# A change to a kernel

A Trainium2 kernel in raw Bass. Each change is traced through the code before it is run; then its result is given, and at the end why.

## The inputs

The reference program's inputs, by name, type and shape:

~~~text
L0_attn_x: float32 [16, 256, 128]
L0_attn_ddlerp_w: float32 [128, 128]
L0_attn_mix_r: float32 [128]
L0_attn_mix_k: float32 [128]
L0_attn_mix_v: float32 [128]
L0_attn_mix_g: float32 [128]
L0_attn_mix_w: float32 [128]
L0_attn_r_w: float32 [128, 128]
L0_attn_k_w: float32 [128, 128]
L0_attn_v_w: float32 [128, 128]
L0_attn_g_w: float32 [128, 128]
L0_attn_w_w: float32 [128, 128]
L0_attn_out_w: float32 [128, 128]
L0_attn_gn_weight: float32 [128]
L0_attn_gn_bias: float32 [128]
L0_ffn_w_gate: float32 [352, 128]
L0_ffn_w_up: float32 [352, 128]
L0_ffn_w_down: float32 [128, 352]
L0_c: float32 [16, 128]
L0_wmod: float32 [128, 768]
L1_attn_W_in: float32 [128, 512]
L1_attn_b_in: float32 [512]
L1_attn_conv_w: float32 [256, 1, 4]
L1_attn_conv_b: float32 [256]
L1_attn_W_bc: float32 [256, 512]
L1_attn_b_bc: float32 [512]
L1_attn_log_decay: float32 [256]
L1_attn_W_out: float32 [256, 128]
L1_attn_b_out: float32 [128]
L1_ffn_gate_w: float32 [128, 32]
L1_ffn_shared_gate_w: float32 [128, 256]
L1_ffn_shared_up_w: float32 [128, 256]
L1_ffn_shared_down_w: float32 [256, 128]
L1_ffn_routed_gate_w: float32 [32, 128, 256]
L1_ffn_routed_up_w: float32 [32, 128, 256]
L1_ffn_routed_down_w: float32 [32, 256, 128]
L1_c: float32 [16, 128]
L1_wmod: float32 [128, 768]
~~~

## The kernel

This version passes the check below. Parts that the changes do not touch are left out, as marked.

~~~python
from contextlib import ExitStack, contextmanager
import concourse.bass as bass
from concourse import mybir
F32 = mybir.dt.float32
I32 = mybir.dt.int32
U32 = mybir.dt.uint32
BF16 = mybir.dt.bfloat16
F32R = mybir.dt.float32r
ALU = mybir.AluOpType
ACT = mybir.ActivationFunctionType
AX = mybir.AxisListType
P = 128
B, T, D = 16, 256, 128
NTOK = B * T
BLK = 512
SEQS = BLK // T
TILES = BLK // P
NB = NTOK // BLK
# ... lines 19 to 35 left out
FI = 256
NSLOT = NTILE + E
SA, CA, GA, SB_, CB, GB = range(6)
MAGIC = 2.0 ** 23
def blocks(eng, body, n=NB):
    with eng.Fori(0, n // 2 - 1) as i:
        for u in (0, 1):
            body(i * 2 + u, u, i, True)
    body(n - 2, 0, n // 2 - 1, True)
    body(n - 1, 1, n // 2 - 1, False)
def lagged(eng, main, tail):
    main(0, 0, 0, 2, 0)
    main(1, 1, 0, 2, 1)
    with eng.Fori(0, NB // 2 - 2) as i:
        main(i * 2 + 2, 0, i + 1, 2, 2)
        main(i * 2 + 3, 1, i + 1, 2, 2)
    main(NB - 2, 0, NB // 2 - 1, 1, 2)
    main(NB - 1, 1, NB // 2 - 1, 0, 2)
    tail(NB - 1, 1, NB // 2 - 1)
# ... lines 55 to 61 left out
def blk(j):
    return bass.ds(j * BLK, BLK)
# ... lines 64 to 81 left out
class Norm:
# ... lines 83 to 103 left out
    def setup_act(self, act):
        act.sem_inc(self.s_h, 1)
    def dve_stats(self, dve, j, u):
        for k in range(TILES):
            last = dve.bn_stats(self.stats[:, u, k, :], self.tokens(u, k))
        last.then_inc(self.s_stats, 1)
        dve.wait_ge(self.s_stats, j + 1)
        dve.sem_inc(self.s_seen, 1)
        for k in range(TILES):
            last = dve.bn_aggr(self.mv[:, u, k, :], self.stats[:, u, k, :])
        last.then_inc(self.s_mean, 1)
        dve.wait_ge(self.s_mean, j + 1)
        dve.tensor_scalar(self.ve[:, u, :], self.mv[:, u, :, 1], LN_EPS, None, ALU.add).then_inc(self.s_ve, 1)
# ... lines 117 to 119 left out
    def dve_normalise(self, dve, j, u):
        dve.wait_ge(self.s_rstd, j + 1)
        for k in range(TILES):
            last = dve.tensor_scalar(self.xhat[:, u, k * P:(k + 1) * P], self.tokens(u, k),
                                     self.mv[:, u, k, 0:1], self.rstd[:, u, k:k + 1],
                                     ALU.subtract, ALU.mult)
        last.then_inc(self.s_xhat, 1)
    def pe_turn(self, pe, ident, j, u):
        pe.wait_ge(self.s_xhat, j + 1)
        pe.wait_ge(self.s_h, j + 1)
        for k in range(TILES):
            last = pe.transpose(self.bank[:, k * P:(k + 1) * P], self.xhat[:, u, k * P:(k + 1) * P], ident[:])
        last.then_inc(self.s_turned, 1)
    def act_modulate(self, act, j, u, out):
        act.wait_ge(self.s_turned, j + 1)
        for s in range(SEQS):
            col = j * SEQS + s
            last = act.activation(out(s), self.bank[:, s * T:(s + 1) * T], ACT.Identity,
                                  bias=self.mod[:, self.shift, bass.ds(col, 1)],
                                  scale=self.mod[:, self.scale, bass.ds(col, 1)])
        last.then_inc(self.s_h, 1)
    def h_ready(self, eng, j):
        eng.wait_ge(self.s_h, j + 2)
class Quantise:
# ... lines 144 to 150 left out
    def largest(self, dve, src, s_done, start=0, width=None):
        width = width or src.shape[-1]
        am = self.am[:, start // QBLK:(start + width) // QBLK]
        dve.tensor_reduce(am, self.by_block(src), AX.X, ALU.max, apply_absolute_value=True).then_inc(s_done, 1)
# ... lines 155 to 164 left out
    def rounded(self, eng, chain, base, s_done, between=None):
        eng.tensor_tensor(self.xn, self.xn, self.ex, ALU.add).then_inc(chain, 1)
# ... lines 167 to 182 left out
def setup(nc, a, k, bank, empty, sorted_rows):
    with ExitStack() as ctx:
        sb = lambda n, s, dt=F32: ctx.enter_context(nc.sbuf_tensor("s0_" + n, s, dt))
# ... lines 186 to 207 left out
        with nc.Block() as block:
# ... lines 209 to 249 left out
            def _(act):
# ... lines 251 to 261 left out
                act.dma_start(k["w_bc"][:], a["L1_attn_W_bc"].rearrange("(c p) n -> p c n", p=P)).then_inc(s_l1, 16)
                act.dma_start(k["w_out"][:], a["L1_attn_W_out"].rearrange("(c p) n -> p c n", p=P)).then_inc(s_l1, 16)
# ... lines 264 to 268 left out
                act.activation(conds[:], cond[:], ACT.Silu).then_inc(s_silu, 1)
# ... lines 270 to 310 left out
                c.link(dve.tensor_reduce(e8[:], k["ident"][:].rearrange("p (h v) -> p v h", v=DH), AX.X, ALU.add))
# ... lines 312 to 323 left out
                c.link(dve.tensor_scalar(k["w_out"][:], k["w_out"][:], 0.5, None, ALU.mult))
# ... lines 325 to 328 left out
            def _(pe):
                pe.wait_ge(s_ident, 1)
                pe.wait_ge(s_silu, 1)
                pe.transpose(bank[2][:, 0:2 * B], conds[:], k["ident"][0:2 * B, 0:2 * B]).then_inc(s_condp, 1)
# ... lines 333 to 340 left out
                for m in range(7):
                    pe.transpose(bank[m // 4][:, (m % 4) * P:(m % 4 + 1) * P], raw[:, m, :], k["ident"][:]).then_inc(s_rawp, 1)
                pe.wait_ge(s_ffq, 1)
                for m in range(2):
                    for n, (o, w) in enumerate(FFC):
                        pe.transpose(bank[4 + m][:, o:o + w], ffq[0:w, (3 * m + n) * P:(3 * m + n + 1) * P],
                                     k["ident"][0:w, 0:w]).then_inc(s_ffp, 1)
                for n, (o, w) in enumerate(FFC):
                    pe.transpose(bank[6][0:w, n * P:(n + 1) * P], ffq[:, 6 * P + o:6 * P + o + w], k["ident"][:]).then_inc(s_ffp, 1)
def attention0_in(nc, a, k, bank, out):
# ... lines 351 to 353 left out
    with ExitStack() as ctx:
        sb = lambda n, s, dt=F32: ctx.enter_context(nc.sbuf_tensor("s1_" + n, s, dt))
# ... lines 356 to 361 left out
        norm = Norm(nc, sb, sem, "n", bank[0], k["mod"][0], SA, CA, lambda u, t: x[:, u, t, :])
# ... lines 363 to 369 left out
        before = lambda u: hp[:, u, :, 0:T]
        bias = k["vec"]
        with nc.Block() as block:
# ... lines 373 to 377 left out
            def _(pool):
                pool.sem_inc(s_dec, 1)
# ... lines 380 to 382 left out
                def body(j, u, i, more):
                    if more:
                        norm.pool_rstd(pool, j + 1, 1 - u)
                    pool.wait_ge(s_p, j + 1)
                    pool.tensor_tensor(seqs(qq[:]), before(u), seqs(pp[:]), ALU.add).then_inc(s_q, 1)
                    pool.wait_ge(s_sw, j + 1)
                    pool.tensor_tensor(out[WW][:, blk(j)], sw[:], decay0[:].to_broadcast([P, BLK]), ALU.mult).then_inc(s_dec, 1)
# ... lines 390 to 393 left out
            def _(dve):
                dve.memset(hp[:, :, :, 0:1], 0.0).then_inc(s_pad, 1)
                dve.sem_inc(s_gate, 1)
# ... lines 397 to 400 left out
                def body(j, u, i, more):
# ... lines 402 to 415 left out
                    for n, (what, _) in enumerate(order):
                        col = (0, 1, 2, 3, 4)[what]
                        dve.scalar_tensor_tensor(out=mixed[:, n, :], in0=d2[:], scalar=bias[:, col:col + 1], in1=qq[:],
                                                 op0=ALU.mult, op1=ALU.add).then_inc(s_mix, 1)
                        if n == 3:
                            dve.wait_ge(s_kept, j * n5 + n5 + 3)
                            dve.tensor_tensor(out[GG][:, blk(j)], bank[2 + 2][:], sg[:], ALU.mult).then_inc(s_gate, 1)
                blocks(dve, body)
            @block.scalar
            def _(act):
                norm.setup_act(act)
                act.sem_inc(s_tanh, 1)
                act.sem_inc(s_kept, n5)
# ... lines 429 to 431 left out
                def body(j, u, i, more):
# ... lines 433 to 438 left out
                    for n, (what, _) in enumerate(order):
                        act.wait_ge(s_pr, j * n5 + n + 1)
                        if what == WW:
# ... lines 442 to 444 left out
                            act.sem_inc(s_sw, 1)
                        elif what == GG:
                            act.activation(sg[:], bank[2 + n][:], ACT.Sigmoid).then_inc(s_kept, 1)
                        else:
                            act.activation(out[what][:, blk(j)], bank[2 + n][:], ACT.Copy).then_inc(s_kept, 1)
                blocks(act, body)
            @block.tensor
            def _(pe):
                pe.wait_ge(s_pad, 1)
                norm.pe_turn(pe, k["ident"], 0, 0)
                def body(j, u, i, more):
                    norm.h_ready(pe, j)
                    pe.wait_ge(s_tanh, j + 1)
                    pe.matmul(bank[1][:], k["w0"][:, 0, :], before(u), start=True, stop=True).then_inc(s_ddp, 1)
                    if more:
                        norm.pe_turn(pe, k["ident"], j + 1, 1 - u)
                    for n, (what, place) in enumerate(order):
                        pe.wait_ge(s_mix, j * n5 + n + 1)
                        pe.wait_ge(s_kept, j * n5 + n + 1)
                        if what == GG:
                            pe.wait_ge(s_gate, j + 1)
                        pe.matmul(bank[2 + n][:], k["w0"][:, place, :], mixed[:, n, :], start=True, stop=True).then_inc(s_pr, 1)
                blocks(pe, body)
def attention0_out(nc, a, k, bank, inp, X):
    RR, KK, VV, GG, WW = range(5)
    with ExitStack() as ctx:
        sb = lambda n, s, dt=F32: ctx.enter_context(nc.sbuf_tensor("s2_" + n, s, dt))
# ... lines 472 to 474 left out
        kv, st = (sb(n, [P, 2, BLK]) for n in ("kv", "state"))
# ... lines 476 to 483 left out
        s_o, s_sq, s_var, s_ln, s_r0, s_sqr, s_newton, s_factor, s_rstd, s_t1, s_y = (sem(n) for n in (
            "centred_sum", "square_ready", "variance", "log_ready", "rstd_guess", "guess_set", "newton_error",
            "newton_factor", "rstd_ready", "normed", "gated"))
        s_op, s_xt, s_xT, s_X, s_eps = (sem(n) for n in ("out_product", "x_turned", "xT_ready", "residual_done", "eps_set"))
# ... lines 488 to 490 left out
        with nc.Block() as block:
# ... lines 492 to 496 left out
            def _(pool):
# ... lines 498 to 500 left out
                def lower_parts(j, u):
                    for n, what in enumerate((VV, RR)):
                        pool.wait_ge(s_upper, j * 2 + n + 1)
                        pool.tensor_tensor(lower[:, u, n, :], inp[what][:, blk(j)], upper[:, u, n, :].bitcast(F32), ALU.subtract).then_inc(s_lower, 1)
                def add_pair(j, q):
                    pool.wait_ge(s_prod, j * DH + 2 * q + 4)
                    pool.wait_ge(s_o, j * NSUM + q + 1)
                    pool.tensor_tensor(pair[:, q, :], prod[:, 2 * q % 4, :], prod[:, 2 * q % 4 + 1, :], ALU.add).then_inc(s_pair, 1)
# ... lines 509 to 514 left out
                def main(j, u, i, more, behind):
                    if more:
                        lower_parts(j + 1, 1 - u)
                    add_pair(j, 0)
                    if behind:
                        newton(j - 1)
                    for q in range(1, NPAIR):
                        add_pair(j, q)
# ... lines 523 to 525 left out
            def _(pe):
# ... lines 527 to 546 left out
                def tail_turn(j, u, i):
                    pe.wait_ge(s_x[u], (i + 1) * 16)
                    pe.wait_ge(s_X, j + 1)
# ... lines 550 to 556 left out
                def tail_out(j):
                    pe.wait_ge(s_xT, j + 2)
                    pe.wait_ge(s_y, j + 1)
                    pe.matmul(bank[XB][:], k["w0"][:, 6, :], y[:], start=True, stop=True).then_inc(s_op, 1)
                def main(j, u, i, more, behind):
# ... lines 562 to 587 left out
                pe.sem_inc(s_o, NSUM)
# ... lines 589 to 592 left out
            def _(dve):
                dve.sem_inc(s_kv, 2)
                dve.sem_inc(s_st, 2)
                dve.sem_inc(s_prod, 2)
                dve.sem_inc(s_pair, NPAIR)
                dve.sem_inc(s_t1, 2)
                dve.sem_inc(s_X, 1)
                def upper_parts(j, u):
                    for n, what in enumerate((VV, RR)):
                        dve.tensor_copy(upper[:, u, n, :], inp[what][:, blk(j)]).then_inc(s_upper, 1)
                def take(j, v):
                    dve.wait_ge(s_vb, j * DH + v + 1)
                    dve.wait_ge(s_st, j * DH + v + 1)
                    dve.tensor_tensor(kv[:, v % 2, :], bank[V[v % 2]][:], inp[KK][:, blk(j)], ALU.mult).then_inc(s_kv, 1)
# ... lines 607 to 611 left out
                def read(j, v):
# ... lines 613 to 618 left out
                    dve.tensor_tensor(prod[:, v % 4, :], bank[R[v % 2]][:], st[:, v % 2, :], ALU.mult).then_inc(s_prod, 1)
# ... lines 620 to 623 left out
                def tail_gate(j):
                    dve.wait_ge(s_t1, j + 3)
                    dve.scalar_tensor_tensor(out=y[:], in0=t1[:], scalar=k["vec"][:, 6:7], in1=inp[GG][:, blk(j)],
                                             op0=ALU.add, op1=ALU.mult).then_inc(s_y, 1)
                def tail_residual(j):
# ... lines 629 to 635 left out
                    last.then_inc(s_X, 1)
                def main(j, u, i, more, behind):
                    for v in range(DH):
# ... lines 639 to 645 left out
                        elif behind:
# ... lines 647 to 649 left out
                        if behind and v == 6:
                            tail_norm(j - 1, 1 - u)
                        if behind and v == 7:
                            tail_gate(j - 1)
                        if behind == 2 and v == 2:
# ... lines 655 to 663 left out
                lagged(dve, main, tail)
            @block.scalar
            def _(act):
                act.sem_inc(s_xT, 1)
                act.sem_inc(s_rstd, 1)
                act.preload_act_table_set("natural_log_exp_and_others")
                act.wait_ge(s_eps, 1)
                def tail(j, u, i):
# ... lines 672 to 674 left out
                    act.activation(sq[:], bank[TAIL][:], ACT.Ln, bias=eps[:]).then_inc(s_ln, 1)
                    act.wait_ge(s_rstd, j + 1)
                    act.activation(var[:], bank[TAIL][:], ACT.Identity, bias=eps[:])
# ... lines 678 to 682 left out
                    act.activation(rsq[:], err[:], ACT.Identity, bias=three_halves[:], scale=-0.5).then_inc(s_factor, 1)
                    act.wait_ge(s_xt, j + 1)
                    act.wait_ge(s_X, j + 1)
                    act.activation(xT[:], bank[XB][:], ACT.Copy).then_inc(s_xT, 1)
                blocks(act, lambda j, u, i, more: tail(j, u, i))
class BlockNorm:
    def __init__(self, nc, sb, sem, k, X, turned, bank, mod, shift, scale):
        self.k, self.X, self.turned = k, X, turned
        self.xs = sb("xs", [P, 2, BLK])
        self.s_x = [sem("x_copied0"), sem("x_copied1")]
        self.s_xt = sem("x_turned")
        self.norm = Norm(nc, sb, sem, "n", bank, mod, shift, scale, lambda u, t: turned[:, t * P:(t + 1) * P])
    def sp_copies(self, sp):
        load_pairs(sp, lambda j, u: sp.dma_start(self.xs[:, u, :], self.X[:, blk(j)]).then_inc(self.s_x[u], 16),
                   lambda j: sp.wait_ge(self.s_xt, j + 1))
    def pe_turn_x(self, pe, j, u, i):
        pe.wait_ge(self.s_x[u], (i + 1) * 16)
        for t in range(TILES):
            last = pe.transpose(self.turned[:, t * P:(t + 1) * P], self.xs[:, u, t * P:(t + 1) * P], self.k["ident"][:])
        last.then_inc(self.s_xt, 1)
    def dve_stats(self, dve, j, u):
        dve.wait_ge(self.s_xt, j + 1)
        self.norm.dve_stats(dve, j, u)
    def pool(self, pool):
        self.norm.setup_pool(pool)
        self.norm.pool_rstd(pool, 0, 0)
        blocks(pool, lambda j, u, i, more: self.norm.pool_rstd(pool, j + 1, 1 - u) if more else None)
def mlp0(nc, a, k, bank, X, experts):
    with ExitStack() as ctx:
        sb = lambda n, s, dt=F32: ctx.enter_context(nc.sbuf_tensor("s3_" + n, s, dt))
        sem = ctx.enter_context(phase_semaphores(nc, "s3_"))
        bn = BlockNorm(nc, sb, sem, k, X, bank[0], bank[1], k["mod"][0], SB_, CB)
        norm = bn.norm
        h, ht, hq, hqT = (sb(n, [P, BLK]) for n in ("h", "ht", "hq", "hqT"))
        sg = sb("sg", [P, 2, FF])
        hid, hidq = sb("hid", [P, TILES * FF]), sb("hidq", [P, TILES * FF])
        hidT = sb("hidT", [P, 3, BLK])
        quant_h = Quantise(quant_buffers(sb, "qh", BLK), BLK, hq[:])
# ... lines 721 to 727 left out
        s_hidt, s_hidT, s_down, s_X = (sem(n) for n in ("hidden_turned", "hiddenT_ready", "down_product", "residual_done"))
        H, G, U, TURN, DOWN = bank[2], (bank[3], bank[4]), (bank[5], bank[6]), (bank[3], bank[4], bank[5]), bank[7]
        nt = TILES
        hsteps = Quantise.SCALES + Quantise.SPACING
        with nc.Block() as block:
            @block.sync
            def _(sp):
                bn.sp_copies(sp)
            @block.gpsimd
            def _(pool):
# ... lines 738 to 746 left out
                def main(j, u, i, more, behind):
                    if more == 2:
                        norm.pool_rstd(pool, j + 2, u)
                    if more:
                        values(j + 1)
                lagged(pool, main, lambda j, u, i: None)
            @block.tensor
            def _(pe):
                def turn_h(j):
                    norm.h_ready(pe, j)
                    pe.wait_ge(s_hqT, j + 1)
                    for t in range(nt):
                        last = pe.transpose(H[:, t * P:(t + 1) * P], h[:, t * P:(t + 1) * P], k["ident"][:])
                    last.then_inc(s_ht, 1)
                def turn_hq(j):
                    pe.wait_ge(s_hq, j + 1)
                    for t in range(nt):
                        last = pe.transpose(H[:, t * P:(t + 1) * P], hq[:, t * P:(t + 1) * P], k["ident"][:])
                    last.then_inc(s_hqt, 1)
                def gate_up(j):
                    pe.wait_ge(s_hqT, j + 2)
                    pe.wait_ge(s_hidT, j * 3 + 3)
                    for t in range(nt):
                        pe.wait_ge(s_hid, j * nt + t + 1)
                        x = hqT[:, t * P:(t + 1) * P]
                        pe.matmul(G[t % 2][:, 0:FF], x, k["gu0"][:, 0:FF], start=True, stop=True)
                        pe.matmul(U[t % 2][:, 0:FF], x, k["gu0"][:, FF:2 * FF], start=True, stop=True).then_inc(s_gu, 1)
                def down(j, tiles):
                    pe.wait_ge(s_hidq, j + 1)
                    pe.wait_ge(s_hid, tiles)
                    for c, (o, w) in enumerate(FFC):
                        for t in range(nt):
                            last = pe.transpose(TURN[c][0:w, t * P:(t + 1) * P], hidq[:, t * FF + o:t * FF + o + w], k["ident"][:])
                        last.then_inc(s_hidt, 1)
                    pe.wait_ge(s_X, j + 1)
                    for c, (o, w) in enumerate(FFC):
                        pe.wait_ge(s_hidT, j * 3 + c + 7)
                        mm = pe.matmul(DOWN[:], k["d0"][0:w, c, :], hidT[0:w, c, :], start=(c == 0), stop=(c == 2))
# ... lines 785 to 792 stand in the diff
                def main(j, u, i, more, behind):
                    if more == 2:
                        bn.pe_turn_x(pe, j + 2, u, i + 1)
                    if more:
                        turn_h(j + 1)
                    if behind:
                        down(j - 1, j * nt + nt + 2)
                    if more == 2:
                        norm.pe_turn(pe, k["ident"], j + 2, u)
                    if more:
                        turn_hq(j + 1)
                        gate_up(j + 1)
                lagged(pe, main, lambda j, u, i: down(j, j * nt + nt + 2))
            @block.vector
            def _(dve):
                dve.sem_inc(s_hid, 2)
                dve.sem_inc(s_X, 1)
# ... lines 810 to 817 left out
                def hidden(j, behind=False):
                    for t in range(nt + 1):
# ... lines 820 to 822 left out
                        if t == 0 and behind:
                            residual(j - 2)
# ... lines 825 to 827 left out
                def residual(j):
                    dve.wait_ge(s_down, j + 1)
                    for s in range(SEQS):
                        xb = X[:, bass.ds(j * BLK + s * T, T)]
                        last = dve.scalar_tensor_tensor(out=xb, in0=DOWN[:, s * T:(s + 1) * T],
                                                        scalar=k["mod"][0][:, GB, bass.ds(j * SEQS + s, 1)], in1=xb,
                                                        op0=ALU.mult, op1=ALU.add)
                    last.then_inc(s_X, 1)
                bn.dve_stats(dve, 0, 0)
                norm.dve_normalise(dve, 0, 0)
                bn.dve_stats(dve, 1, 1)
                norm.dve_normalise(dve, 1, 1)
# ... lines 840 to 842 left out
                def main(j, u, i, more, behind):
                    if more:
                        h_scales(j + 1)
                    if more == 2:
                        bn.dve_stats(dve, j + 2, u)
# ... lines 848 to 850 left out
                    if more == 2:
                        norm.dve_normalise(dve, j + 2, u)
                    if more:
                        h_spacing(j + 1)
                    if behind:
                        dve.wait_ge(s_hidt, j * 3)
                    quant_hid.behind_scales(dve, hid[:], s_steps, base, s_hidq)
                    if more:
                        hidden(j + 1, behind)
                    elif behind:
                        residual(j - 1)
                lagged(dve, main, lambda j, u, i: residual(j))
            @block.scalar
            def _(act):
# ... lines 865 to 870 left out
                act.sem_inc(s_hqT, 1)
                act.sem_inc(s_hidT, 6)
                act.preload_act_table(ACT.Silu)
                def modulate(j, u):
                    norm.act_modulate(act, j, u, lambda s: h[:, s * T:(s + 1) * T])
# ... lines 876 to 881 left out
                def silu(j):
                    for t in range(nt):
                        act.wait_ge(s_gu, j * nt + t + 1)
                        act.wait_ge(s_hid, j * nt + t + 1)
                        act.activation(sg[:, t % 2, :], G[t % 2][:, 0:FF], ACT.Silu).then_inc(s_sg, 1)
# ... lines 887 to 890 left out
                modulate(0, 0)
                keep_turned(0)
                modulate(1, 1)
                copy_hq(0)
                silu(0)
                def main(j, u, i, more, behind):
                    if more:
                        keep_turned(j + 1)
                    if behind:
                        copy_hidden(j - 1)
                    if more == 2:
                        modulate(j + 2, u)
                    if more:
                        copy_hq(j + 1)
                        silu(j + 1)
                lagged(act, main, lambda j, u, i: copy_hidden(j))
                act.wait_ge(s_w, 64)
def attention1(nc, k, bank, X):
    with ExitStack() as ctx:
        sb = lambda n, s, dt=F32: ctx.enter_context(nc.sbuf_tensor("s4_" + n, s, dt))
        sem = ctx.enter_context(phase_semaphores(nc, "s4_"))
        bn = BlockNorm(nc, sb, sem, k, X, bank[0], bank[1], k["mod"][1], SA, CA)
        norm = bn.norm
        h = sb("h", [P, BLK])
# ... lines 915 to 921 stand in the diff
        s_bc, s_b, s_st, s_yc, s_y, s_out, s_r, s_X = (sem(n) for n in (
            "bc_product", "b_ready", "state_ready", "yc_ready", "y_ready", "out_product", "r_ready", "residual_done"))
        B_, C_, U_, G_, OUT = (bank[6], bank[7]), (bank[2], bank[3]), (bank[4], bank[5]), (bank[6], bank[7]), bank[2]
        with nc.Block() as block:
            @block.sync
            def _(sp):
                bn.sp_copies(sp)
            @block.gpsimd
            def _(pool):
                bn.pool(pool)
            @block.tensor
            def _(pe):
                def w_in(j):
                    norm.h_ready(pe, j)
                    for m in range(4):
                        if m < 2:
                            pe.wait_ge(s_u, j * 2 + m + 1)
# ... lines 939 to 952 stand in the diff
                    for c in range(2):
                        mm = pe.matmul(OUT[:], k["w_out"][:, c, :], yc[:, c, :], start=(c == 0), stop=(c == 1))
# ... lines 955 to 971 stand in the diff
                dve.sem_inc(s_conv, 1)
                def conv(j):
                    for c in range(2):
                        dve.wait_ge(s_u, j * 2 + c + 3)
                        cc = seqs(cv[:, c, :])
                        for n in range(CONV):
                            src = ups[:, c, :, pad - n:pad - n + T]
                            w = k["conv_w"][:, c, pad - n:pad - n + 1]
                            if n == 0:
                                ins = dve.tensor_scalar(cc, src, w, None, ALU.mult)
                            else:
                                dve.wait_ge(s_cv, j * (2 * pad) + (c * pad + n))
                                ins = dve.scalar_tensor_tensor(out=cc, in0=src, scalar=w, in1=cc, op0=ALU.mult, op1=ALU.add)
                            if n < pad:
                                ins.then_inc(s_cv, 1)
                            else:
# ... lines 988 to 1002 stand in the diff
                        dve.scalar_tensor_tensor(out=yc[:, c, :], in0=C_[c][:], scalar=k["b_bc"][:, 2 + c:3 + c], in1=st[:, c, :],
                                                 op0=ALU.add, op1=ALU.mult).then_inc(s_yc, 1)
                    for c in range(2):
# ... lines 1006 to 1016 stand in the diff
                act.sem_inc(s_u, 2)
                act.sem_inc(s_th, 2)
# ... lines 1019 to 1026 stand in the diff
                        act.activation(ups[:, c, :, pad:pad + T], seqs(U_[c][:]), ACT.Identity, bias=k["b_in"][:, c:c + 1]).then_inc(s_u, 1)
# ... lines 1028 to 1054 stand in the diff
        sem = ctx.enter_context(phase_semaphores(nc, "s5_"))
        bn = BlockNorm(nc, sb, sem, k, X, bank[0], bank[1], k["mod"][1], SB_, CB)
        norm = bn.norm
        h = sb("h", [P, 2, BLK])
        mx, tmx, score = (sb(n, [P, TILES]) for n in ("mx", "tmx", "score"))
        s_ht, s_lg, s_mx, s_lc, s_tmx, s_score, s_rows, s_xk, s_hk = (sem(n) for n in (
            "h_turned", "logit_product", "max_ready", "logits_kept", "tanh_ready", "score_ready", "rows_ready",
            "x_kept", "h_kept"))
        H, LG = bank[2:4], bank[4]
        with nc.Block() as block:
            @block.sync
            def _(sp):
                bn.sp_copies(sp)
            @block.gpsimd
            def _(pool):
                pool.iota(rows[:, :, D], pattern=[[P, NTILE]], base=0, channel_multiplier=1,
                          allow_small_or_imprecise_dtypes=True)
                norm.setup_pool(pool)
                norm.pool_rstd(pool, 0, 0)
                def body(j, u, i, more):
                    if more:
                        norm.pool_rstd(pool, j + 1, 1 - u)
                    pool.wait_ge(norm.s_h, j + 2)
                    pool.tensor_copy(X[:, blk(j)], h[:, u, :]).then_inc(s_hk, 1)
                blocks(pool, body)
            @block.tensor
            def _(pe):
                def turn_x(j, u, i):
                    pe.wait_ge(s_xk, j + 1)
                    bn.pe_turn_x(pe, j, u, i)
                def heads(j, u):
# ... lines 1086 to 1091 left out
                    for t in range(TILES):
                        last = pe.transpose(H[u][:, t * P:(t + 1) * P], h[:, u, t * P:(t + 1) * P], k["ident"][:])
                    last.then_inc(s_ht, 1)
                turn_x(0, 0, 0)
                norm.pe_turn(pe, k["ident"], 0, 0)
                def body(j, u, i, more):
                    if more:
                        turn_x(j + 1, 1 - u, i + u)
                    heads(j, u)
                    if more:
                        norm.pe_turn(pe, k["ident"], j + 1, 1 - u)
                blocks(pe, body)
            @block.vector
            def _(dve):
                dve.sem_inc(s_lc, 1)
                bn.dve_stats(dve, 0, 0)
                norm.dve_normalise(dve, 0, 0)
                def body(j, u, i, more):
                    if more:
                        bn.dve_stats(dve, j + 1, 1 - u)
                    dve.wait_ge(s_lg, j + 1)
                    lg = LG[:, 0:TILES * E].rearrange("p (t e) -> p t e", e=E)
                    dve.tensor_reduce(mx[:], lg, AX.X, ALU.max).then_inc(s_mx, 1)
                    dve.tensor_copy(logits[:, bass.ds(j * (TILES * E), TILES * E)], LG[:, 0:TILES * E]).then_inc(s_lc, 1)
                    if more:
                        norm.dve_normalise(dve, j + 1, 1 - u)
                    dve.wait_ge(s_tmx, j + 1)
                    dve.wait_ge(s_rows, j + 2)
                    dve.tensor_scalar(score[:], tmx[:], 0.5, 0.5, ALU.mult, ALU.add).then_inc(s_score, 1)
                blocks(dve, body)
            @block.scalar
            def _(act):
                norm.setup_act(act)
                act.sem_inc(s_xk, 1)
                act.sem_inc(s_rows, 2)
                act.sem_inc(s_hk, 1)
                act.preload_act_table(ACT.Tanh)
                def keep_x(j):
                    act.wait_ge(bn.s_xt, j + 1)
                    act.wait_ge(norm.s_xhat, j + 1)
                    act.activation(xtok[:, blk(j)], bank[0][:], ACT.Copy).then_inc(s_xk, 1)
                def modulate(j, u):
                    norm.act_modulate(act, j, u, lambda s: h[:, u, s * T:(s + 1) * T])
                keep_x(0)
                modulate(0, 0)
                def body(j, u, i, more):
                    act.wait_ge(s_mx, j + 1)
                    act.activation(tmx[:], mx[:], ACT.Tanh, scale=0.5).then_inc(s_tmx, 1)
                    if more:
                        keep_x(j + 1)
                        act.wait_ge(s_hk, j + 1)
                        modulate(j + 1, 1 - u)
                    act.wait_ge(s_score, j + 1)
                    act.wait_ge(s_ht, j + 1)
                    for t in range(TILES):
                        last = act.activation(rows[:, bass.ds(j * TILES + t, 1), 0:D], H[u][:, t * P:(t + 1) * P].unsqueeze(1),
                                              ACT.Identity, scale=score[:, t:t + 1])
                    last.then_inc(s_rows, 1)
                blocks(act, body)
def route(nc, k, bank, X, xtok, gate, logits, rows, slot, tile_expert, sorted_rows):
    n = NTILE * E
    with ExitStack() as ctx:
        sb = lambda m, s, dt=F32: ctx.enter_context(nc.sbuf_tensor("s6_" + m, s, dt))
# ... lines 1155 to 1163 left out
        sg, hid = sb("sg", [P, 2, BLK]), sb("hid", [P, 2, 2, BLK])
# ... lines 1165 to 1172 left out
        GU, DN, GATE = bank[4:8], bank[0:2], bank[7]
        half = lambda m: slice(m * 512, (m + 1) * 512)
        with nc.Block() as block:
            @block.vector
            def _(dve):
                dve.sem_inc(s_scaled, 2)
                dve.sem_inc(s_sum, 1)
                c = Chain(dve, s_dve)
                c.link(dve.tensor_reduce(mx[:], by_tile(logits[:]), AX.X, ALU.max))
                c.link(dve.tensor_tensor(by_tile(eq[:]), by_tile(logits[:]), mx[:].unsqueeze(2).to_broadcast([P, NTILE, E]), ALU.is_equal))
                c.link(dve.tensor_tensor(by_tile(eq[:]), by_tile(eq[:]), desc_by_tile, ALU.mult))
                c.link(dve.tensor_reduce(mx[:], by_tile(eq[:]), AX.X, ALU.max))
                c.link(dve.tensor_tensor(by_expert(hotb[:]).rearrange("p e t -> p t e"), desc_by_tile,
                                         mx[:].unsqueeze(2).to_broadcast([P, NTILE, E]), ALU.is_equal))
                c.link(dve.tensor_copy(beforeb[:], k["before"][:]))
# ... lines 1188 to 1190 left out
                for m in range(2):
                    c.link(dve.tensor_tensor_scan(cum[:, half(m)], k["reset"][:, half(m)], bank[2 + m][:], 0.0, ALU.mult, ALU.add))
                count = by_expert(cum[:])[:, :, NTILE - 1]
                c.link(dve.tensor_scalar(nt[:], count, 1.0 / P, (P - 1.0) / P - 0.5 + 0.5 / P, ALU.mult, ALU.add))
                c.link(dve.tensor_scalar(nt[:], nt[:], MAGIC, -MAGIC, ALU.add, ALU.add))
                c.link(dve.tensor_tensor_scan(end[:], k["ones"][:, 0:E], nt[:], 0.0, ALU.mult, ALU.add))
                c.link(dve.tensor_tensor(start[:], end[:], nt[:], ALU.subtract))
                c.link(dve.tensor_scalar(start[:], start[:], float(P), None, ALU.mult))
                for m in range(2):
                    c.link(dve.tensor_tensor(cum[:, half(m)], cum[:, half(m)], bank[2 + m][:], ALU.subtract))
                    c.link(dve.tensor_tensor(cum[:, half(m)], cum[:, half(m)], bank[m][:], ALU.add))
                c.link(dve.tensor_tensor(by_expert(cum[:]), by_expert(cum[:]), start[:].unsqueeze(2).to_broadcast([P, E, NTILE]), ALU.add))
# ... lines 1203 to 1211 left out
                def body(j, u, i, more):
                    if more:
                        hidden(j + 1, 1 - u)
                    dve.wait_ge(s_down, j + 1)
                    g = gate[:, bass.ds(j * SEQS, SEQS), :].unsqueeze(2).to_broadcast([P, SEQS, TILES // SEQS, D])
                    d4 = DN[u][:].rearrange("p (s t d) -> p s t d", s=SEQS, d=D)
                    s4 = diag[:].rearrange("p (s t) d -> p s t d", s=SEQS)
                    dve.wait_ge(s_sum, j + 1)
                    dve.tensor_tensor(s4, d4, g, ALU.mult).then_inc(s_scaled, 1)
                    dve.wait_ge(s_scaled, j + 3)
                    dve.tensor_tensor(xtok[:, blk(j)], xtok[:, blk(j)], diag[:].rearrange("p c d -> p (c d)"), ALU.add).then_inc(s_sum, 1)
# ... lines 1223 to 1229 left out
            def _(pe):
# ... lines 1231 to 1240 left out
                def gate_up(j):
                    for m in range(2):
                        pe.wait_ge(s_hid, j * 2 + m + 1)
                        for part in range(2):
                            o = part * FI + m * P
                            mm = pe.matmul(GU[2 * m + part][:], k["sh_gu"][:, o:o + P], X[:, blk(j)], start=True, stop=True)
                        mm.then_inc(s_sh, 1)
                gate_up(0)
                pe.wait_ge(s_slot, 1)
                def body(j, u, i, more):
                    if more:
                        gate_up(j + 1)
                    pe.wait_ge(s_hid, j * 2 + 4)
                    pe.wait_ge(s_scaled, j + 1)
                    for t in range(TILES):
                        for m in range(2):
                            mm = pe.matmul(DN[u][:, t * D:(t + 1) * D], hid[:, u, m, t * P:(t + 1) * P], k["sh_d"][:, m, :],
                                           start=(m == 0), stop=(m == 1))
                    mm.then_inc(s_down, 1)
                blocks(pe, body)
            @block.scalar
            def _(act):
# ... lines 1263 to 1266 left out
                def body(j, u, i, more):
                    for m in range(2):
                        act.wait_ge(s_sh, j * 2 + m + 1)
                        act.wait_ge(s_hid, j * 2 + m + 1)
                        act.activation(sg[:, m, :], GU[2 * m][:], ACT.Silu).then_inc(s_sg, 1)
                blocks(act, body)
            @block.gpsimd
            def _(pool):
                pool.sem_inc(s_hid, 2)
# ... lines 1276 to 1278 left out
                    pool.tensor_tensor(diag[:], k["ident"][:].unsqueeze(1).to_broadcast([P, 4, D]),
                                       k["mod"][1][:, GB, q * 4:(q + 1) * 4].unsqueeze(2).to_broadcast([P, 4, D]), ALU.mult)\
# ... lines 1281 to 1286 left out
def experts_run(nc, k, bank, experts, tile_expert, sorted_rows, routed_rows):
    ew = 2 * FI + 2 * D
    GROUP, BODY, RING = 4, 8, 4
    with ExitStack() as ctx:
        sb = lambda m, s, dt=F32: ctx.enter_context(nc.sbuf_tensor("s7_" + m, s, dt))
# ... lines 1292 to 1301 left out
        XT, GU, HT, DN = bank[0:2], bank[2:4], bank[4:6], bank[6:8]
# ... lines 1303 to 1312 left out
        with nc.Block() as block:
            @block.sync
            def _(sp):
                def free(g):
                    sp.wait_ge(s_xt, g * GROUP + GROUP)
                    sp.sem_inc(s_turned, 1)
# ... lines 1319 to 1323 left out
            def _(pe):
                def expert(n):
                    return pe.value_load(tile_expert[0:1, bass.ds(n, 1)], min_val=0, max_val=E - 1)
                def turn_x(n, s, q):
                    pe.wait_ge(s_x[s // GROUP], q * 16 + 16)
                    pe.wait_ge(s_xT, n + 1)
                    pe.transpose(XT[s % 2][:, 0:P], xt[:, s // GROUP, s % GROUP, 0:D], k["ident"][:]).then_inc(s_xt, 1)
# ... lines 1331 to 1340 left out
                def down(n, u, e):
                    pe.wait_ge(s_hT, n + 3)
                    pe.wait_ge(s_ok, n + 1)
                    for c in range(2):
                        mm = pe.matmul(DN[u][:, 0:D], hT[:, u, c * P:(c + 1) * P], experts[:, bass.ds(e * ew + (2 * FI + c * D), D)],
                                       start=(c == 0), stop=(c == 1))
                    mm.then_inc(s_dn, 1)
# ... lines 1348 to 1362 left out
            def _(act):
                act.sem_inc(s_xT, 2)
                act.sem_inc(s_ok, 2)
# ... lines 1366 to 1369 left out
                def silu(n, u):
                    act.wait_ge(s_gu, n + 1)
                    act.wait_ge(s_hid, n + 1)
                    act.activation(sg[:, u, :], GU[u][:, 0:FI], ACT.Silu).then_inc(s_sg, 1)
# ... lines 1374 to 1388 left out
            def _(dve):
                dve.sem_inc(s_hid, 2)
                dve.sem_inc(s_hT, 2)
# ... lines 1392 to 1409 left out
            def _(pool):
                with pool.Fori(0, NSLOT // BODY) as q:
                    for s in range(BODY):
                        pool.wait_ge(s_ok, q * BODY + (s + 3))
                        pool.wait_ge(s_tok, q * (BODY // GROUP) + (s // GROUP + 1))
                        pool.sem_inc(s_go, 1)
# ... lines 1416 to 1419 left out
def finish(nc, xtok, gate, routed_rows, out):
    with ExitStack() as ctx:
        sb = lambda m, s, dt=F32: ctx.enter_context(nc.sbuf_tensor("s8_" + m, s, dt))
        sem = ctx.enter_context(phase_semaphores(nc, "s8_"))
        y, o = sb("y", [P, 2, BLK]), sb("o", [P, 2, BLK])
        s_y = [sem("y_loaded0"), sem("y_loaded1")]
# ... lines 1426 to 1429 left out
        with nc.Block() as block:
            @block.sync
            def _(sp):
                load_pairs(sp, lambda j, u: sp.dma_start(
                    tiles(y[:, u, :]), routed_rows[bass.ds(j * BLK, BLK), :].rearrange("(t p) d -> p t d", p=P)).then_inc(s_y[u], 16),
                    lambda j: sp.wait_ge(s_ys, j + 1))
            @block.vector
            def _(dve):
                def body(j, u, i, more):
                    g = gate[:, bass.ds(j * SEQS, SEQS), :].unsqueeze(2).to_broadcast([P, SEQS, TILES // SEQS, D])
                    four = lambda x: x.rearrange("p (s t d) -> p s t d", s=SEQS, d=D)
                    dve.wait_ge(s_y[u], i * 16 + 16)
                    dve.wait_ge(s_st[u], i * 16 + 16)
                    dve.tensor_tensor(four(o[:, u, :]), four(y[:, u, :]), g, ALU.mult).then_inc(s_ys, 1)
                    dve.wait_ge(s_ys, j + 1)
                    dve.tensor_tensor(o[:, u, :], o[:, u, :], xtok[:, blk(j)], ALU.add).then_inc(s_o, 1)
                blocks(dve, body)
            @block.scalar
            def _(act):
                for u in (0, 1):
                    act.sem_inc(s_st[u], 16)
                def body(j, u, i, more):
                    act.wait_ge(s_o, j + 1)
                    act.dma_start(ov[:, bass.ds(j * TILES, TILES), :], tiles(o[:, u, :])).then_inc(s_st[u], 16)
# ... lines 1454 to 1456 left out
def program(nc, a, out, sorted_rows, routed_rows):
    with ExitStack() as ctx:
        def sb(name, shape, dt=F32):
            return ctx.enter_context(nc.sbuf_tensor(name, shape, dt))
        bank = [ctx.enter_context(nc.psum_tensor(f"bank{i}", [P, 512], F32)) for i in range(8)]
        k = {
            "ident": sb("ident", [P, P]), "before": sb("before", [P, P]), "ones": sb("ones", [P, P]),
            "desc": sb("desc", [P, E]), "slots": sb("slots", [P, NSLOT]), "vec": sb("vec", [P, 8]),
            "b_in": sb("b_in", [P, 4]), "b_bc": sb("b_bc", [P, 4]), "b_gate": sb("b_gate", [P, 2]),
            "conv_b": sb("conv_b", [P, 2]), "conv_w": sb("conv_w", [P, 2, CONV]), "w_in": sb("w_in", [P, 2 * DI]),
            "w_bc": sb("w_bc", [P, 2, 2 * DI]), "w_out": sb("w_out", [P, 2, D]), "route": sb("route", [P, E]),
# ... lines 1468 to 1470 left out
        X = sb("X", [P, NTOK])
# ... lines 1472 to 1516 left out
~~~

## The check

Each version is built for the chip and then run in the instruction-level simulator with its race detector on. The run must end, and the outputs must be finite and agree with the reference within bounds. A version can fail by a data race, a semaphore race, a deadlock, NaN or inf, wrong values, a read of memory that it has not written, or a refusal by the build. The simulator fills memory that was never written with NaN and refuses most reads of bytes that still belong to an earlier tile.

## Change 1, to the kernel above

~~~diff
--- before.py
+++ after.py
@@ -785,8 +785,8 @@
                     mm.then_inc(s_down, 1)
                 bn.pe_turn_x(pe, 0, 0, 0)
                 norm.pe_turn(pe, k["ident"], 0, 0)
+                bn.pe_turn_x(pe, 1, 1, 0)
                 turn_h(0)
-                bn.pe_turn_x(pe, 1, 1, 0)
                 norm.pe_turn(pe, k["ident"], 1, 1)
                 turn_hq(0)
                 gate_up(0)
@@ -915,7 +915,8 @@
         pad = CONV - 1
         ups = sb("ups", [P, 2, SEQS, pad + T])
         th = sb("th", [P, 2, 2, BLK])
-        cv, us, bs, st, yc = (sb(n, [P, 2, BLK]) for n in ("cv", "us", "bs", "st", "yc"))
+        us = sb("us", [P, 2, 2, BLK])
+        cv, bs, st, yc = (sb(n, [P, 2, BLK]) for n in ("cv", "bs", "st", "yc"))
         r = sb("r", [P, BLK])
         s_pad, s_in, s_u, s_th, s_cv, s_conv, s_us = (sem(n) for n in (
             "pads_zeroed", "in_product", "u_ready", "gate_ready", "conv_steps", "conv_done", "us_ready"))
@@ -939,14 +940,13 @@
                         else:
                             pe.wait_ge(s_th, j * 2 + m - 1)
                         pe.matmul((U_ + G_)[m][:], k["w_in"][:, m * P:(m + 1) * P], h[:], start=True, stop=True).then_inc(s_in, 1)
-                def w_bc(j):
-                    pe.wait_ge(s_th, j * 2 + 4)
+                def w_bc(j, u):
                     pe.wait_ge(s_us, j * 2 + 2)
                     for m in range(4):
                         if m == 2:
                             pe.wait_ge(s_r, j + 1)
                         for c in range(2):
-                            mm = pe.matmul((B_ + C_)[m][:], k["w_bc"][:, c, m * P:(m + 1) * P], us[:, c, :], start=(c == 0), stop=(c == 1))
+                            mm = pe.matmul((B_ + C_)[m][:], k["w_bc"][:, c, m * P:(m + 1) * P], us[:, u, c, :], start=(c == 0), stop=(c == 1))
                         mm.then_inc(s_bc, 1)
                 def w_out(j):
                     pe.wait_ge(s_y, j * 2 + 2)
@@ -955,17 +955,25 @@
                     mm.then_inc(s_out, 1)
                 bn.pe_turn_x(pe, 0, 0, 0)
                 norm.pe_turn(pe, k["ident"], 0, 0)
+                bn.pe_turn_x(pe, 1, 1, 0)
                 w_in(0)
-                def body(j, u, i, more):
-                    if more:
-                        bn.pe_turn_x(pe, j + 1, 1 - u, i + u)
-                    w_bc(j)
-                    if more:
-                        norm.pe_turn(pe, k["ident"], j + 1, 1 - u)
-                        pe.wait_ge(s_b, j * 2 + 2)
+                norm.pe_turn(pe, k["ident"], 1, 1)
+                def main(j, u, i, more, behind):
+                    if more == 2:
+                        bn.pe_turn_x(pe, j + 2, u, i + 1)
+                    if more:
+                        if behind:
+                            pe.wait_ge(s_b, j * 2)
                         w_in(j + 1)
-                    w_out(j)
-                blocks(pe, body)
+                        pe.wait_ge(s_th, j * 2 + 6)
+                    else:
+                        pe.wait_ge(s_th, j * 2 + 4)
+                    if behind:
+                        w_out(j - 1)
+                    w_bc(j, u)
+                    if more == 2:
+                        norm.pe_turn(pe, k["ident"], j + 2, u)
+                lagged(pe, main, lambda j, u, i: w_out(j))
             @block.vector
             def _(dve):
                 dve.memset(ups[:, :, :, 0:pad], 0.0).then_inc(s_pad, 1)
@@ -988,15 +996,24 @@
                                 ins.then_inc(s_conv, 1)
                 bn.dve_stats(dve, 0, 0)
                 norm.dve_normalise(dve, 0, 0)
+                bn.dve_stats(dve, 1, 1)
+                norm.dve_normalise(dve, 1, 1)
                 conv(0)
-                def body(j, u, i, more):
-                    if more:
-                        bn.dve_stats(dve, j + 1, 1 - u)
+                def residual(j):
+                    dve.wait_ge(s_r, j + 2)
+                    dve.tensor_tensor(X[:, blk(j)], r[:], X[:, blk(j)], ALU.add).then_inc(s_X, 1)
+                def main(j, u, i, more, behind):
+                    if more == 2:
+                        bn.dve_stats(dve, j + 2, u)
+                    if more:
+                        conv(j + 1)
                     for c in range(2):
                         dve.wait_ge(s_b, j * 2 + c + 1)
                         dve.tensor_tensor_scan(st[:, c, :], k["decay1"][:, c, :], bs[:, c, :], 0.0, ALU.mult, ALU.add).then_inc(s_st, 1)
-                    if more:
-                        norm.dve_normalise(dve, j + 1, 1 - u)
+                    if more == 2:
+                        norm.dve_normalise(dve, j + 2, u)
+                    if behind:
+                        residual(j - 1)
                     for c in range(2):
                         dve.wait_ge(s_st, j * 2 + c + 1)
                         dve.wait_ge(s_bc, j * 4 + c + 3)
@@ -1006,11 +1023,7 @@
                         dve.wait_ge(s_yc, j * 2 + c + 1)
                         dve.scalar_tensor_tensor(out=yc[:, c, :], in0=th[:, u, c, :], scalar=1.0, in1=yc[:, c, :],
                                                  op0=ALU.add, op1=ALU.mult).then_inc(s_y, 1)
-                    if more:
-                        conv(j + 1)
-                    dve.wait_ge(s_r, j + 2)
-                    dve.tensor_tensor(X[:, blk(j)], r[:], X[:, blk(j)], ALU.add).then_inc(s_X, 1)
-                blocks(dve, body)
+                lagged(dve, main, lambda j, u, i: residual(j))
             @block.scalar
             def _(act):
                 norm.setup_act(act)
@@ -1019,8 +1032,9 @@
                 act.sem_inc(s_r, 1)
                 act.preload_act_table(ACT.Silu)
                 act.wait_ge(s_pad, 1)
+                def modulate(j, u):
+                    norm.act_modulate(act, j, u, lambda s: h[:, s * T:(s + 1) * T])
                 def keep_in(j, u):
-                    norm.act_modulate(act, j, u, lambda s: h[:, s * T:(s + 1) * T])
                     for c in range(2):
                         act.wait_ge(s_in, j * 4 + c + 1)
                         act.wait_ge(s_conv, j * 2 + 1)
@@ -1028,27 +1042,34 @@
                     for c in range(2):
                         act.wait_ge(s_in, j * 4 + c + 3)
                         act.activation(th[:, u, c, :], G_[c][:], ACT.Tanh, bias=k["b_gate"][:, c:c + 1], scale=0.5).then_inc(s_th, 1)
-                def silu(j):
+                def silu(j, u):
                     for c in range(2):
                         act.wait_ge(s_conv, j * 2 + c + 2)
-                        act.activation(us[:, c, :], cv[:, c, :], ACT.Silu, bias=k["conv_b"][:, c:c + 1]).then_inc(s_us, 1)
-                keep_in(0, 0)
-                silu(0)
-                def body(j, u, i, more):
-                    for c in range(2):
-                        act.wait_ge(s_bc, j * 4 + c + 1)
-                        act.activation(bs[:, c, :], B_[c][:], ACT.Identity, bias=k["b_bc"][:, c:c + 1]).then_inc(s_b, 1)
-                    if more:
-                        keep_in(j + 1, 1 - u)
+                        act.activation(us[:, u, c, :], cv[:, c, :], ACT.Silu, bias=k["conv_b"][:, c:c + 1]).then_inc(s_us, 1)
+                def keep_out(j):
                     act.wait_ge(s_out, j + 1)
                     for s in range(SEQS):
                         seq = bass.ds(j * SEQS + s, 1)
                         last = act.activation(r[:, s * T:(s + 1) * T], OUT[:, s * T:(s + 1) * T], ACT.Identity,
                                               bias=k["gab"][:, seq], scale=k["mod"][1][:, GA, seq])
                     last.then_inc(s_r, 1)
-                    if more:
-                        silu(j + 1)
-                blocks(act, body)
+                modulate(0, 0)
+                keep_in(0, 0)
+                modulate(1, 1)
+                silu(0, 0)
+                def main(j, u, i, more, behind):
+                    if more:
+                        keep_in(j + 1, 1 - u)
+                    if behind:
+                        keep_out(j - 1)
+                    for c in range(2):
+                        act.wait_ge(s_bc, j * 4 + c + 1)
+                        act.activation(bs[:, c, :], B_[c][:], ACT.Identity, bias=k["b_bc"][:, c:c + 1]).then_inc(s_b, 1)
+                    if more:
+                        silu(j + 1, 1 - u)
+                    if more == 2:
+                        modulate(j + 2, u)
+                lagged(act, main, lambda j, u, i: keep_out(j))
 def experts_in(nc, k, bank, X, logits, rows, xtok):
     with ExitStack() as ctx:
         sb = lambda n, s, dt=F32: ctx.enter_context(nc.sbuf_tensor("s5_" + n, s, dt))
~~~

### Trace

1. The hunks in order.
- mlp0 PE prologue: `bn.pe_turn_x(pe, 1, 1, 0)` moves above `turn_h(0)`. It touches bank[0], `xs`, `s_xt`.
- attention1 buffers: `us` becomes [P, 2, 2, BLK]; `cv, bs, st, yc` keep their shape. Growth is 4 KiB a partition.
- `w_bc(j, u)` reads `us[:, u, c, :]` and loses its `s_th` wait.
- The PE loop becomes `lagged`, with `w_in` one block ahead and `w_out` one behind. It touches banks 0 to 7, `s_b`, `s_th`, `s_y`, `s_r`.
- DVE: stats and normalise run two ahead, `conv(j + 1)` moves before the scans, and `residual(j - 1)` moves before `yc`.
- ACT: `modulate` is split from `keep_in`; `keep_in(j + 1)` runs first, then `keep_out(j - 1)`, `bs`, `silu`, `modulate(j + 2)`.

2. mlp0. Does turning block 1 into bank[0] hit readers of block 0? The preceding `norm.pe_turn(pe, k["ident"], 0, 0)` waits `s_xhat >= 1`, which DVE sets after its last read of bank[0] for block 0. Its other wait is on the x copy, which needs nothing from `turn_h`. That move is ordered.

3. Starting values in attention1: `s_u` 2, `s_th` 2, `s_r` 1, `s_conv` 1, `s_h` 1. The first trip of PE: `w_in(0)` waits `s_h >= 2`, `s_u` 1 and 2, `s_th` 1 and 2, so only the modulate is outstanding. `pe_turn(1)` waits `s_h >= 2`, after modulate(0) has read bank[1].

4. Banks 6 and 7 serve both `G_` and `B_`. `w_in(j+1)` waits `s_b >= 2j`, which means both `bs` copies of block j-1 are done. `w_bc(j)` then follows `s_th >= j*2 + 6`, that is 2 + 2(j+2), so `th` of block j+1 has left the banks. On the last trip 2j+4 covers every `th`. These agree.

5. Bank 2 serves `C_[0]` and `OUT`. `w_out(j-1)` waits `s_y >= 2j`, so DVE has read C of block j-1. `w_bc(j)` at m == 2 waits `s_r >= j + 1`, so `keep_out(j-1)` is done. Bank 3 is covered by the same `s_y`. Banks 4 and 5 are covered by `s_u >= (j+1)*2 + m + 1`.

6. Can the schedule lock? Middle trip j=1. ACT `keep_in(2)` needs `s_in` up to 12 from PE `w_in(2)` and `s_conv >= 5`, which is conv(1), done in DVE main(0). PE `w_in(2)` needs `s_b >= 2` and `s_h >= 4`, both from ACT main(0). Then PE `w_out(0)` needs `s_y >= 2` from DVE main(0), ACT `keep_out(0)` follows, PE passes `s_r >= 2`, and ACT writes `bs` of block 1, which releases the DVE scans. DVE main(0) needs only block 0 products, `s_xt >= 3` and `s_u` 5 and 6. The last trip needs no turn, and the tail needs `s_y` 2NB. No cycle appears.

7. Single buffers.
- `h`: `modulate(j+2)` follows `keep_in(j+1)`, which waited for all four `s_in` of that block.
- `cv`: `conv(j+1)` waits for `s_u` from `keep_in(j+1)`, which ACT runs after `silu(j)`; the Trainium skill's TensorE page calls the ACT queue strict FIFO.
- `ups`: `s_conv >= (j+1)*2 + 1` means conv(j) is complete.
- `bs`: it is rewritten after `keep_out(j-1)`, whose `s_out` follows `s_y` of j-1, hence the scans.
- `yc`: DVE's `residual(j-1)` waits `s_r >= j+1`, which follows `w_out(j-1)`.
- `r`: `keep_out(j)` follows `s_y` of j, after `residual(j-1)`.

8. `us` slot 1-u: `silu(j+1, 1-u)` replaces block j-1. ACT has already waited `s_bc >= 4j + 2`, and the Trainium skill's TensorE page says matmuls start and complete in program order, so all of `w_bc(j-1)` is finished.

9. `th` kept its two slots, but `keep_in` moved ahead. Does anything make ACT's write of block j+1 wait for DVE's read of block j-1 in the same slot? Take j=1. ACT main(1) begins with `keep_in(2, 0)`, writing `th[:, 0, c, :]`. The reader of block 0 is `in0=th[:, u, c, :]` with u=0, at the end of DVE main(0), which increments `s_y`.
 ACT's own waits before that write are `s_in >= 9..12` and `s_conv >= 5`. The fifth `s_conv` comes from conv(1), near the start of DVE main(0), before the `th` reads.

10. Follow `s_in` 11 back through PE. Main(0) does `turn_x(2)`, `w_in(1)`, `s_th >= 6`, `w_bc(0)`, and `pe_turn(2)` with `s_xhat >= 3`. Normalise(2) stands in DVE main(0) before the `yc` and `y` instructions, so it proves nothing about them. Main(1) does `turn_x(3)` (a DMA wait), `s_b >= 2`, then `w_in(2)` with `s_h >= 4`, `s_u` 5 and 6, `s_th` 5 and 6. All of those come from ACT main(0), which waited on `s_in`, `s_bc` 1 and 2, `s_conv` up to 5 and `s_turned >= 3`. None depends on `s_y`.
 PE's first wait on `s_y` is `w_out(0)`, after `w_in(2)`; ACT's first dependence on it is `keep_out(0)`, after `keep_in(2)`.

11. Could the norm path close it? `pool_rstd` for block 2 is partly left out, but it feeds normalise(2), which DVE runs before the `th` reads. Stats(3), which would follow them, feeds only `pe_turn(3)`, after `w_bc(1)`. So no printed edge joins the DVE reads of `th[:, 0]` to ACT's overwrite. In the old body the same write of block j+1 came after the previous trip's `act.wait_ge(s_out, j + 1)`, which stood behind `s_y`; that cover is gone. The gap recurs for every j from 1 to NB-2.

12. Remaining items. `xhat` and bank[0] two ahead: `pe_turn_x(j+2)` follows `pe_turn(j+1)` with `s_xhat >= j+2`, and DVE stats wait `s_xt >= j+3`, which comes after `pe_turn(j)` has read the `xhat` slot. The new operands keep legal shapes for a matmul and an activation. The SBUF total cannot be formed from the printed lines.

13. Weighing. The banks, the other buffers and the liveness hold. The missing order between DVE's `th` read for block j-1 and ACT's `th` write for block j+1 does not depend on the schedule, and a race detector should report it first at block 2. Values might well be right, since DVE often has time to finish. The forecast is a data race on `th`.

Verdict before the run: it fails with a data race (chance of passing: 7 in 100).

### Result

The version failed with a data race.

~~~text
RaceCondition: Single-core race (core 0)
WRITE(s4_th) without proper synchronization with prior op READ(s4_th) which is DVE instruction #821, but this WRITE is only synchronized with DVE instructions through #818.
Prior Instruction I-4432 : DVE TensorScalarPtr wait:S[s4_yc_ready]>=1 out=[dt.float32@s4_yc_set:[[1024, 128], [1, 512]]] in=[dt.float32@s4_th_set:[[2048, 128], [1, 512]], 1, dt.float32@s4_yc_set:[[1024, 128], [1, 512]]] op0=AluOpType.add reverse0=False op1=AluOpType.mult reverse1=False apply_transpose=False is_tensor_scalar_addr=False is_scalar_tensor_tensor=True is_tensor_tensor_scan=False negate_second_output=False  update:S[s4_y_ready]++1
Current Instruction I-4786 : ACT Activation wait:S[s4_in_product]>=11 out=[dt.float32@s4_th_set:[[2048, 128], [1, 512]]] in=[dt.float32@bank6_set:[[512, 128], [1, 512]], dt.float32@b_gate_set:[[2, 128], [1, 1]], 0.5, 0] func=ActivationFunctionType.Tanh  update:S[s4_gate_ready]++1
~~~

## Trying a fix

Steps 9 to 11 found this: DVE #821 (I-4432) is the block 0 read of `th`, ACT I-4786, waiting `s4_in_product` >= 11, is block 2's overwrite, synchronized only through #818. A repair must make `keep_in(j + 1)` wait for `s_y` of block j-1.

~~~diff
--- before.py
+++ after.py
@@ -1060,4 +1060,6 @@
                 def main(j, u, i, more, behind):
                     if more:
+                        if behind:
+                            act.wait_ge(s_y, j * 2)
                         keep_in(j + 1, 1 - u)
                     if behind:
~~~

`s_y` starts at 0 and gains two per block, so 2j covers both `th` reads of block j-1. DVE `main(j-1)` reaches them using only ACT work up to `main(j-1)`, so no cycle arises. The next `s_y` increments follow `keep_out(j-1)`, hence this wait, so it adds no semaphore race. The other reused slots were rechecked and look ordered; left-out norm lines and a hidden second race are the remaining risk. Chance of passing: 90 in 100.

The patched version passed the check.

The pass confirms the missing order on `th`; the patched version was not run on a chip. It cures the fault and keeps the reordering. `act.wait_ge(s_y, j * 2)` covers both halves and also holds back the `ups` copies of block j+1, which do not need it. A narrower place is each half just before the `Tanh` in `keep_in`, with a guard for blocks 0 and 1.

## Why change 1 failed

The rule comes from the code: a tile with two slots, written by one engine and read by another, needs, before the write of block j+1, a wait that follows the last read of block j-1, directly or through other waits. Before the change the previous trip's `act.wait_ge(s_out, j + 1)` stood in front of that write, and `w_out` had waited for `s_y`.

A chip could be harmed: the Trainium skill's architecture page says engines run in parallel and unsynchronised access to the same memory is a real hazard. An early write would gate block 0 with block 2's values; not run.

The trace in hindsight. Steps 9 to 11 decided it: they find the slot, the reader and the write, and they recount correctly that no wait on `s_y` comes before `w_out(0)`.

Step 6 is false in "DVE main(0) needs only block 0 products, `s_xt >= 3` and `s_u` 5 and 6". It also waits for `s_b` 1 and 2, and for `s_rstd` 3 in normalise(2). ACT posts those `s_b` after `s_bc` 1 and 2; the lines that post `s_rstd` are left out, but the patched version ran to its end with one wait more, so the finding of no cycle stands.

Step 11 touched left-out `pool_rstd` lines; the message settles that they give no order. The patched version keeps the reordering and passes, so the check objects neither to the bank, `us` and `xhat` orders of steps 4 to 8 and 12 nor to the mlp0 move. The trace named no second fault, and the run showed none.

To carry over. When a software pipeline moves a producer ahead of the previous block's drain step, check for each double-buffered tile, including those the diff leaves alone, that the write of block j+1 is still ordered after the last read of block j-1, by a chain of waits where the two stand on different engines.
